# A change to a kernel

A Trainium2 kernel in raw Bass. Each change is traced through the code before it is run; then its result is given, and at the end why.

## The inputs

From the reference program:

~~~python
kernel_name = 'mk_decoder_preln_d1_seqx_r8_0a7ec4'
~~~

The reference program's inputs, by name, type and shape:

~~~text
x: float32 [8, 256, 256]
ctx_2048: float32 [8, 64, 256]
mask_1xSxS2_ff0: float32 [1, 256, 64]
L0_attn_W_in: float32 [8512, 256]
L0_attn_conv_w: float32 [4352, 1, 4]
L0_attn_conv_b: float32 [4352]
L0_attn_dt_bias: float32 [64]
L0_attn_A_log: float32 [64]
L0_attn_D_param: float32 [64]
L0_attn_norm_w: float32 [4096]
L0_attn_W_out: float32 [256, 4096]
L0_xattn_Wq: float32 [256, 2048]
L0_xattn_bq: float32 [2048]
L0_xattn_Wk: float32 [256, 512]
L0_xattn_bk: float32 [512]
L0_xattn_Wv: float32 [256, 512]
L0_xattn_bv: float32 [512]
L0_xattn_Wo: float32 [2048, 256]
L0_xattn_qn_w: float32 [128]
L0_xattn_kn_w: float32 [128]
L0_ffn_w_router: float32 [8, 256]
L0_ffn_wg: float32 [8, 640, 256]
L0_ffn_wu: float32 [8, 640, 256]
L0_ffn_wd: float32 [8, 256, 640]
L0_ffn_sg: float32 [2, 640, 256]
L0_ffn_su: float32 [2, 640, 256]
L0_ffn_sd: float32 [2, 256, 640]
~~~

## The kernel

This version passes the check below. Parts that the changes do not touch are left out, as marked.

~~~python
from contextlib import ExitStack
import concourse.bass as bass
from concourse import mybir
F32 = mybir.dt.float32
F32R = mybir.dt.float32r
I32 = mybir.dt.int32
U32 = mybir.dt.uint32
ALU = mybir.AluOpType
ACT = mybir.ActivationFunctionType
AX_X = mybir.AxisListType.X
P = 128
HID = 256
KK = HID // P
TOK = 8 * 256
NT = TOK // P
TG = 512
NG = TOK // TG
TPG = TG // P
# ... lines 19 to 44 left out
def mamba_phase(nc, xres, ident, raw, banks, scratch, tiny, xT, next_loads, keys, split, x, w_xz, w_bc, w_dt, conv_w, conv_b, dt_bias, a_log, d_param, norm_w,
# ... lines 46 to 53 left out
    CB = 2
# ... lines 55 to 59 left out
    N = NG * NCT
    XZ = 2 * KK * P
    RING = 4
    AHEAD = 3
    EARLY = 2 * TPG
# ... lines 65 to 67 left out
    with ExitStack() as ctx:
        def sb(name, shape, dt=F32):
            return ctx.enter_context(nc.sbuf_tensor("m_" + name, shape, dt))
        def sem(name):
            s = ctx.enter_context(nc.semaphore("m_" + name))
            numbers.append(s.num)
            return s
        a_dram = nc.dram_tensor("a_by_head", [NG, NH, TG], F32, kind="Internal").ap()
# ... lines 76 to 120 left out
        xn = flat[:, CB * TG:3 * CB * TG].rearrange("p (n c) -> p n c", n=EARLY)
# ... lines 122 to 131 left out
        x_loaded = [sem(f"x_loaded{g}") for g in range(NG)]
# ... lines 133 to 197 left out
        def _(sp):
# ... lines 199 to 250 left out
            for c in range(1, AHEAD):
# ... lines 252 to 257 left out
            for k in range(-2, N):
# ... lines 259 to 261 left out
                if AHEAD <= k + 4 < NCT:
# ... lines 263 to 265 left out
                if j == 24 and 0 <= g < NG - 1:
                    a_store(g + 1)
                if k == (NG - 1) * NCT + 2:
                    sp.wait_ge(w_lo_done, NCT)
                    sp.wait_ge(a_stored, 32 * NG)
                    sp.wait_ge(cb_done, BG * NG)
# ... lines 272 to 274 left out
        def _(pool):
# ... lines 276 to 312 left out
            def w_low(c):
                if c < AHEAD:
                    pool.wait_ge(w_hi_act, c + 1)
                else:
                    pool.wait_ge(w_hi_pool, c - AHEAD + 1)
# ... lines 318 to 357 left out
            for c in range(AHEAD):
# ... lines 359 to 362 left out
            w_high(AHEAD)
            w_low(AHEAD)
            for n in range(N):
# ... lines 366 to 380 left out
                if g < NG - 2:
# ... lines 382 to 384 left out
            root(NG - 1)
        @block.scalar
        def _(act):
# ... lines 388 to 467 left out
            def normalise(n):
                act.wait_ge(ln_off, n // TPG - 1)
                act.wait_ge(xT_ready, n - TPG - (TPG if n < EARLY + TPG else 0) + 1)
                act.activation(xn[:, xn_slot(n), :], xres[:, n, :], ACT.Identity, bias=mv[:, n, 1:2],
                               scale=rstd[:, n:n + 1]).then_inc(normed_late, 1)
            def prepare_next(n):
                h, j = n // NCT + 1, n % NCT
                if j in (10, 12) and h + 1 < NG:
# ... lines 476 to 493 left out
                if j in (14, 28) and h + 1 < NG:
# ... lines 495 to 566 left out
        def _(dve):
# ... lines 568 to 576 left out
            def normalise(n):
                dve.wait_ge(ln_rstd, n // TPG + 1)
                dve.tensor_scalar(xn[:, xn_slot(n), :], xres[:, n, :], mv[:, n, 0:1], rstd[:, n:n + 1],
# ... lines 580 to 695 left out
            def prepare_next(n):
                h, j = n // NCT + 1, n % NCT
                if h + 1 < NG:
# ... lines 699 to 773 left out
            for n in range(N):
                turned = n % NCT == 1 and n > 1
                more = n + 1 < N
# ... lines 777 to 780 left out
                if more:
# ... lines 782 to 785 left out
                if more:
# ... lines 787 to 795 left out
                elif more:
# ... lines 797 to 809 left out
            mean_out(NG - 1)
            add_out(NG - 1)
        @block.tensor
        def _(pe):
            def turn(n):
                if n < EARLY:
                    pe.wait_ge(normed, n + 1)
                    xn_n, ps = xn[:, n, :], tile_bank(n)
                    if n >= 4:
                        pe.wait_ge(xT_lo_done, n - 3)
                else:
                    pe.wait_ge(normed_late, n - EARLY + 1)
                    xn_n, ps = xn[:, xn_slot(n), :], tile_bank(n)
# ... lines 823 to 879 left out
            def c_times_b(h, b):
# ... lines 881 to 888 left out
                elif h + 1 < NG:
# ... lines 890 to 959 left out
            def sums(g):
                pe.wait_ge(g_summed, (g + 1) * NCT)
                if g < NG - 2:
                    pe.wait_ge(xT_lo_done, (g + 3) * TPG)
                elif g < NG - 1:
# ... lines 965 to 982 left out
            def prepare_next(n):
# ... lines 984 to 992 left out
                if j == 13 and h + 1 < NG:
# ... lines 994 to 1004 left out
                if j == 27 and h + 1 < NG:
# ... lines 1006 to 1042 left out
            sums(NG - 1)
# ... lines 1044 to 1050 left out
def cross_attention_phase(nc, xres, ident, raw, banks, xn_ffn, logits, routes, wr_parts, wq_parts, x2_loaded, k_ready, wq_split, retired, next_weights, first_dense,
# ... lines 1052 to 1057 left out
    NB = NT // mask.shape[1]
# ... lines 1059 to 1068 left out
    with ExitStack() as ctx:
        def sb(name, shape, dt=F32):
            return ctx.enter_context(nc.sbuf_tensor("a_" + name, shape, dt))
        def sem(name):
            return ctx.enter_context(nc.semaphore("a_" + name))
# ... lines 1074 to 1077 left out
        which = sb("which", [P, QUAD, LANE])
        xn = sb("xn", [P, TB, HID])
# ... lines 1080 to 1113 left out
        AHEAD = 2
        first_hi, first_lo = (sb(n, [P, AHEAD, 2, KK, P], F32R) for n in ("first_hi", "first_lo"))
# ... lines 1116 to 1188 left out
        def _(pool):
# ... lines 1190 to 1218 left out
            def first_parts():
                pool.wait_ge(first_loaded, 16)
                for it in range(AHEAD):
# ... lines 1222 to 1246 left out
        def _(act):
# ... lines 1248 to 1328 left out
            for b in range(NB):
                more = b + 1 < NB
                if more:
# ... lines 1332 to 1335 left out
                if more:
                    q_out(b + 1, 3)
                if b >= 1 and more:
                    f_high(b - 1)
                if more:
# ... lines 1341 to 1343 left out
                if more:
                    sT_copy(b + 1, 0)
                exp(b, 1)
                if more:
# ... lines 1348 to 1350 left out
                if b >= 1 and more:
# ... lines 1352 to 1355 left out
                if more:
# ... lines 1357 to 1362 left out
                if not more:
# ... lines 1364 to 1371 left out
        def _(dve):
# ... lines 1373 to 1379 left out
            def norm(b):
# ... lines 1381 to 1383 left out
                for q in range(TB):
                    t = b * TB + q
                    dve.tensor_scalar(xn[:, q, :], xres[:, t, :], mv[:, t, 0:1], rstd[:, t:t + 1],
# ... lines 1387 to 1551 left out
        def _(pe):
            def ln_T(b):
# ... lines 1554 to 1556 left out
                for q in range(TB):
                    for k in range(KK):
                        last = pe.transpose(ps_m[:, (q * KK + k) * P:(q * KK + k + 1) * P],
                                            xn[:, q, k * P:(k + 1) * P], ident)
# ... lines 1561 to 1615 left out
            def scores(b, q):
                pe.wait_ge(sT_done, (b + 1) * NU)
                if b + q > 0:
                    pe.wait_ge(scaled, b * TB + q)
                else:
                    pe.wait_ge(kT_done, NP)
                for n in range(HP):
                    at = n % 2 * TT + q * P
                    last = pe.transpose(ps_s[:, n * P:(n + 1) * P], sT[:, n // 2, at:at + P], ident)
                last.then_inc(scores_ready, 1)
# ... lines 1626 to 1660 left out
                                     stop=n == HP - 1)
                last.then_inc(out_ready, 1)
            def f_T(b):
                pe.wait_ge(f_normed, (b + 1) * TB)
                pe.wait_ge(xT_lo_done, min(b + 3, NB))
                if b + 3 > NB:
                    pe.wait_ge(q_veps, NB)
                    pe.wait_ge(logits_done, b)
                for q in range(TB):
                    for k in range(KK):
                        last = pe.transpose(ps_m[:, (q * KK + k) * P:(q * KK + k + 1) * P],
                                            xn_ffn[:, b * TB + q, k * P:(k + 1) * P], ident)
                last.then_inc(f_T_ready, 1)
            def f_logits(b):
                pe.wait_ge(f_lo_done, b + 1)
                pe.wait_ge(wr_done, 2)
                hi, lo = x2_parts(b)
                for q in range(TB):
                    ts = slice(q * P, (q + 1) * P)
                    terms = [(a[:, k, ts], w[:, k, :]) for k in range(KK)
                             for a, w in ((hi, wr_hi), (hi, wr_lo), (lo, wr_hi))]
                    for m, (a, w) in enumerate(terms):
                        last = pe.matmul(ps_m[:, q * E:(q + 1) * E], a, w, start=m == 0, stop=m == len(terms) - 1)
                last.then_inc(logits_ready, 1)
            def first_gate_up(it):
                pe.wait_ge(first_split, it + 1)
                if it == 0:
                    pe.wait_ge(first_x2, 32)
                    pe.wait_ge(sT_done, NB * NU)
                else:
                    pe.wait_ge(scaled, NT)
                banks_of = ps_q[0:2] if it == 0 else (ps_s[:, 0:TG], ps_s[:, TG:2 * TG])
                for g, (bank, ready) in enumerate(zip(banks_of, (gate_ready, up_ready))):
                    terms = [(w[:, it, g, k, :], a[:, k, 0:TG]) for k in range(KK)
                             for w, a in ((first_hi, wq_hi), (first_hi, wq_lo), (first_lo, wq_hi))]
                    for m, (w, a) in enumerate(terms):
                        last = pe.matmul(bank[:, :], w, a, start=m == 0, stop=m == len(terms) - 1)
                    last.then_inc(ready, 1)
            def values(v):
                for k in range(KK):
                    last = pe.matmul(ps_v[v], wv_sb[:, k, v * D:(v + 1) * D], cT[:, k, :], start=k == 0, stop=k == KK - 1)
                last.then_inc(v_ready, 1)
            values(0)
            values(1)
            ln_T(0)
            values(2)
            pe.wait_ge(wq_split, 2 * KK)
            for n in range(HP):
                q_pair(0, n)
                if n == 1:
                    values(3)
            for p in range(NP):
                pe.wait_ge(k_scaled, p + 1)
                pe.wait_ge(k_biased, p + 1)
                for v in range(NKV):
                    last = pe.transpose(ps_k[p][:, v * P:(v + 1) * P], k_tok[:, p, v * D:(v + 1) * D], ident)
                last.then_inc(kT_ready, 1)
            pe.wait_ge(v_done, NKV)
            pe.wait_ge(consts_done, 2 + QUAD)
            sum_squares(0)
            for n in range(HP):
                value_weights(0, n)
                if n == 1:
                    sum_T(0)
            ln_T(1)
            for i in range(NU):
                scores_T(0, i)
            scores(0, 0)
            for b in range(NB):
                more = b + 1 < NB
# ... lines 1731 to 1739 stand in the diff
                    q_pair(b + 1, 4)
                    q_pair(b + 1, 5)
                probs_T(b, 0)
                if more:
                    scores_T(b + 1, 0)
                    q_pair(b + 1, 6)
                attend(b, 0)
                if more:
                    scores_T(b + 1, 1)
                    q_pair(b + 1, 7)
# ... lines 1750 to 1756 stand in the diff
                    sum_squares(b + 1)
                    if b % 2 == 1:
                        for n in range(HP):
                            value_weights((b + 1) // 2, n)
                    scores_T(b + 1, 3)
                if b == NB - 2:
                    sum_T(b + 1)
                probs_T(b, 1)
                if more:
                    if b < NB - 2:
                        sum_T(b + 1)
                    scores(b + 1, 0)
                if b + 2 < NB:
                    ln_T(b + 2)
# ... lines 1771 to 1776 stand in the diff
            raw[:, n:n + width // P * HID].rearrange("p (i c) -> p i c", c=HID))
def ffn_phase(nc, xres, ident, raw, banks, xn, xT_parts, score, routes, wr_parts, inputs_loaded, first_dense, w_gate_up, w_down, out):
    wr_hi, wr_lo = wr_parts
    E = wr_hi.shape[-1]
    E_ALL = w_down.shape[0]
    I = w_gate_up.shape[-1]
    IT = I // P
    EPS = 1e-5
    TOP = 2
    TILES = TOP * NT + E - 1
    UNITS = NG
    HT = UNITS * IT
    CH = [(c, min(c + HID, I)) for c in range(0, I, HID)]
    NCH = len(CH)
    SLOTS = 3
    PART = 2 * KK * I
    WIDE = 2 * (PART + IT * HID)
    XR = 4
    LATE = 2
    DONE = NT - LATE
    RANKED = NT - 2 * LATE
    COMBINED = [*([t] for t in range(TPG)), [], *([t] for t in range(TPG, NT - 2)), [NT - 2, NT - 1]]
    with ExitStack() as ctx:
        def sb(name, shape, dt=F32):
            return ctx.enter_context(nc.sbuf_tensor("f_" + name, shape, dt))
        def sem(name):
            return ctx.enter_context(nc.semaphore("f_" + name))
        x_sorted = nc.dram_tensor("x_sorted", [TILES * P, HID], F32, kind="Internal").ap()
        y_sorted = nc.dram_tensor("y_sorted", [TILES * P, HID], F32, kind="Internal").ap()
        st = sb("st", [P, LATE, 6])
        mv = sb("mv", [P, LATE, 2])
        rstd = sb("rstd", [P, LATE])
        neg_half = sb("neg_half", [P, LATE])
        xT_hi, xT_lo = xT_parts
        earlier, first, both = routes
        below = sb("below", [P, P])
        counts = sb("counts", [P, 3, E])
        steps = sb("steps", [P, NT])
        tile_no = sb("tile_no", [P, TILES])
        sign = sb("sign", [P, E])
        ones = sb("ones", [P, P])
        place = sb("place", [P, TOP, NT], U32)
        table = sb("table", [P, 2 * TILES + E], I32)
        weight = sb("weight", [P, TOP, NT])
        total = sb("total", [P, NT])
        wgu_raw, wd_raw = expert_parts(raw, I)
        room = sb("room", [P, SLOTS * WIDE + 4 * I], F32R)
        parts = room[:, 0:SLOTS * WIDE].rearrange("p (s w) -> p s w", s=SLOTS)
        wgu_hi, wgu_lo = (parts[:, :, n * PART:(n + 1) * PART].rearrange("p s (g k i) -> p s g k i", g=2, k=KK)
                          for n in range(2))
        wd_hi, wd_lo = (parts[:, :, 2 * PART + n * IT * HID:2 * PART + (n + 1) * IT * HID]
                        .rearrange("p s (i c) -> p s i c", i=IT) for n in range(2))
        silu = sb("silu", [P, 2, I])
        h = sb("h", [P, 2, I])
        h_room = [room[:, (SLOTS - 1) * WIDE + n * IT * TG:(SLOTS - 1) * WIDE + (n + 1) * IT * TG] for n in range(4)]
        h_hi, h_lo = ([w.rearrange("p (i t) -> p i t", i=IT) for w in h_room[2 * n:2 * n + 2]] for n in range(2))
        t_room = [room[:, SLOTS * WIDE + n * I:SLOTS * WIDE + (n + 1) * I] for n in range(4)]
        th_hi, th_lo = ([w.rearrange("p (i t) -> p i t", i=IT) for w in t_room[2 * n:2 * n + 2]] for n in range(2))
        xg = sb("xg", [P, XR, HID])
        y = sb("y", [P, XR, HID])
        before = xg[:, 3, 0:2 * NT * E].rearrange("p (r t e) -> p r t e", r=2, t=NT)
        gT_hi = sb("gT_hi", [P, 2, KK, P], F32R)
        gT_lo = sb("gT_lo", [P, 2, KK, P], F32R)
        zeros = gT_hi[:, 0].rearrange("p k t -> p (k t)").bitcast(F32)
        ps_first, first_x2, gate_ready, up_ready = first_dense
        ps_gate, ps_up = ([ps_first[g], banks[:, g * TG:(g + 1) * TG]] for g in range(2))
        ps_gu = ps_gate + ps_up
        ps_hT = banks[:, 2 * TG:4 * TG]
        ps_gT = ctx.enter_context(nc.psum_tensor("f_ps_gT", [P, TG], F32))
        ps_y = ctx.enter_context(nc.psum_tensor("f_ps_y", [P, TG], F32))
# ... lines 1847 to 1853 stand in the diff
            sem(n) for n in ("ln_stats", "ln_aggr", "ln_veps", "ln_rstd", "normed", "xT_ready", "xT_hi_done",
                             "xT_lo_done", "consts_done"))
        (logits_ready, score_exp, route_step, chosen_done, count_ready, place_ready, table_done) = (
            sem(n) for n in ("logits_ready", "score_exp", "route_step", "chosen_done", "count_ready",
                             "place_ready", "table_done"))
        passed = sem("passed")
        w_hi_done, w_split, raw_loaded = sem("w_hi_done"), sem("w_split"), sem("raw_loaded")
        part_hi_done, part_split, counts_in = sem("part_hi_done"), sem("part_split"), sem("counts_in")
        next_hi_done, next_split = sem("next_hi_done"), sem("next_split")
        (silu_done, h_done, h_hi_done, h_lo_done, out_ready, out_added) = (
            sem(n) for n in ("silu_done", "h_done", "h_hi_done", "h_lo_done", "out_ready", "out_added"))
        (gT_ready, gT_hi_done, gT_lo_done, chunk_ready, chunk_silu, chunk_done, hT_ready, hT_hi_done, hT_lo_done,
         tiles_done, y_done, combined) = (
            sem(n) for n in ("gT_ready", "gT_hi_done", "gT_lo_done", "chunk_ready", "chunk_silu", "chunk_done",
                             "hT_ready", "hT_hi_done", "hT_lo_done", "tiles_done", "y_done", "combined"))
        AHEAD = 2
        PARTS = [*range(AHEAD, IT), *range(AHEAD)]
        PIECES = IT + 2
        FIRST_PIECE = 2 * IT - 1
        def piece(gate_up, down, n):
            if n < IT:
                return gate_up[:, :, :, n * P:(n + 1) * P]
            return down[:, 0:3, :] if n == IT else down[:, 3:IT, :]
        block = ctx.enter_context(nc.Block())
        @block.sync
        def _(sp):
            sp.wait_ge(consts_done, 1)
            sp.dma_start(x_sorted.rearrange("(t p) c -> p t c", p=P),
                         zeros.unsqueeze(1).broadcast_to([P, TILES, HID])).then_inc(cleared, 16)
            def load(t):
# ... lines 1884 to 1890 stand in the diff
                if t + XR < TILES:
                    load(t + XR)
                sp.wait_ge(y_done, t + 1)
                sp.dma_start(y_sorted[t * P:(t + 1) * P, :], y[:, t % XR, :]).then_inc(y_stored[t % XR], 16)
            out_t = out.rearrange("b (n p) c -> p (b n) c", p=P)
            for g in range(0, NT, 2):
                sp.wait_ge(out_added, NT + g + 2)
                sp.dma_start(out_t[:, g:g + 2, :], xres[:, g:g + 2, :]).then_inc(stored, 16)
            sp.wait_ge(stored, 16 * (NT // 2))
        @block.gpsimd
        def _(pool):
            pool.memset(zeros, 0.0).then_inc(consts_done, 1)
            pool.memset(neg_half[:], -0.5).then_inc(consts_done, 1)
            pool.memset(below[:], 1.0).then_inc(consts_done, 1)
            pool.memset(sign[:], 1.0).then_inc(consts_done, 1)
            pool.memset(ones[:], 1.0).then_inc(consts_done, 1)
            pool.iota(tile_no[:], pattern=[[1, TILES]], base=0, channel_multiplier=0,
                      allow_small_or_imprecise_dtypes=True).then_inc(consts_done, 1)
            pool.iota(steps[:], pattern=[[P, NT]], base=0, channel_multiplier=0,
                      allow_small_or_imprecise_dtypes=True).then_inc(consts_done, 1)
            pool.wait_ge(consts_done, 7)
            pool.memset(sign[:, 1:E:SLOTS], 1.0 - SLOTS).then_inc(consts_done, 1)
            pool.memset(steps[:, 0:1], -1.0).then_inc(consts_done, 1)
            pool.affine_select(out=below[:], in_=below[:], compare_op=ALU.is_gt, fill=0.0, base=0,
                               pattern=[[1, P]], channel_multiplier=-1).then_inc(consts_done, 1)
            pool.wait_ge(ln_aggr, 1)
            pool.tensor_scalar(rstd[:], mv[:, :, 1], EPS, 0.0, ALU.add, ALU.add).then_inc(ln_veps, 1)
            pool.wait_ge(ln_veps, 1)
            pool.tensor_tensor(rstd[:], rstd[:], neg_half[:], ALU.pow).then_inc(ln_rstd, 1)
            def w_high(j):
                for hi, src in ((wgu_hi[:, j % SLOTS], wgu_raw), (wd_hi[:, j % SLOTS], wd_raw)):
                    pool.tensor_copy(hi, src[:]).then_inc(w_hi_done, 1)
            def w_low(j):
                pool.wait_ge(w_hi_done, 2 * j - 1)
                s = j % SLOTS
                pool.tensor_tensor(wgu_lo[:, s], wgu_raw[:], wgu_hi[:, s].bitcast(F32), ALU.subtract)\
                    .then_inc(w_split, 1)
                pool.tensor_tensor(wd_lo[:, s], wd_raw[:], wd_hi[:, s].bitcast(F32), ALU.subtract)\
                    .then_inc(w_split, 1)
            def load(j):
                if j == 2:
                    pool.wait_ge(next_split, PIECES)
                else:
                    pool.wait_ge(w_split, max(2 * j - 3, 1))
                pool.dma_start(wgu_raw, w_gate_up[j]).then_inc(raw_loaded, 16)
                pool.dma_start(wd_raw, w_down[j]).then_inc(raw_loaded, 16)
            pool.wait_ge(w_hi_done, 1)
            for it in range(IT):
                last = pool.tensor_tensor(wd_lo[:, 0, it], wd_raw[:, it], wd_hi[:, 0, it].bitcast(F32), ALU.subtract)
            last.then_inc(w_split, 1)
            pool.wait_ge(part_split, IT)
            load(1)
# ... lines 1943 to 1953 stand in the diff
                    pool.wait_ge(out_ready, UNITS * TPG)
                else:
                    if j == SLOTS + 1:
                        pool.wait_ge(table_done, 2)
                    e = 2 * TILES + j - SLOTS - 1
                    ended = pool.value_load(table[0:1, e:e + 1], min_val=0, max_val=TILES)
                    wait_apart(pool, tiles_done, ended + 1, passed)
                pool.wait_ge(raw_loaded, 32 * j)
                w_high(j)
                w_low(j)
            for u in range(XR):
                pool.wait_ge(y_stored[u], 16 * len(range(u, TILES, XR)))
            for n in range(NT):
                if n and n % TPG == 0:
                    pool.wait_ge(gathered[n // TPG - 1], 16 * TOP * TPG)
                if n >= NT // TOP:
                    pool.wait_ge(combined, TOP * (n - NT // TOP + 1))
                for r in range(TOP):
                    pool.indirect_dma_start(xn[:, (TOP * n + r) % NT, :], None, y_sorted,
                                            bass.IndirectOffsetOnAxis(place[:, r, n:n + 1], 0))\
                        .then_inc(gathered[n // TPG], 16)
        @block.scalar
        def _(act):
            def next_high(n):
                if n == 0:
                    act.wait_ge(raw_loaded, 32)
                act.activation(piece(wgu_hi[:, 1], wd_hi[:, 1], n), piece(wgu_raw, wd_raw, n), ACT.Copy)\
                    .then_inc(next_hi_done, 1)
            def part_high(n):
                it = PARTS[n]
                cols = slice(it * P, (it + 1) * P)
                act.activation(wgu_hi[:, 0, :, :, cols], wgu_raw[:, :, :, cols], ACT.Copy).then_inc(part_hi_done, 1)
            def xT_high(i):
                n = DONE + i
                act.wait_ge(xT_ready, i + 1)
                act.activation(xT_hi[:, :, n * P:(n + 1) * P],
                               ps_xT[i % 2][:, 0:KK * P].rearrange("p (k t) -> p k t", k=KK),
                               ACT.Copy).then_inc(xT_hi_done, 1)
            act.wait_ge(inputs_loaded, 48)
            part_high(0)
            def dense(d):
                def to_hi(k):
                    u, it = k // IT, k % IT
                    n, unit = d * HT + k, d * UNITS + u
                    act.wait_ge(h_done, n + 1)
                    if it == 0 and u >= 2:
                        act.wait_ge(out_ready, (unit - 1) * TPG)
                    if d == 1 and k == 0:
                        act.wait_ge(tiles_done, 1 + TILES)
                    act.activation(h_hi[u % 2][:, it, :], h[:, n % 2, 0:TG], ACT.Copy).then_inc(h_hi_done, 1)
                for k in range(HT):
                    n = d * HT + k
                    act.wait_ge(gate_ready, n + 1)
                    if k >= 2:
                        act.wait_ge(h_done, n - 1)
                    elif d == 1:
                        act.wait_ge(chunk_done, NCH * TILES)
                    act.activation(silu[:, n % 2, 0:TG], ps_gate[n % 2][:, :], ACT.Silu).then_inc(silu_done, 1)
                    if k > 0:
                        to_hi(k - 1)
                    if d == 0 and k < AHEAD:
                        part_high(k + 1)
                    if d == 0 and k == AHEAD:
                        xT_high(0)
                        xT_high(1)
                        for n in range(AHEAD + 1, IT):
                            part_high(n)
                    if d == 0 and k == IT - 1:
                        act.activation(wd_hi[:, 0], wd_raw, ACT.Copy).then_inc(w_hi_done, 1)
                    if d == 0 and k == AHEAD + 1:
                        act.wait_ge(route_step, 2)
# ... lines 2025 to 2042 left out
            def hT_high(t):
# ... lines 2044 to 2048 left out
                act.activation(th_hi[t % 2], ps_hT[:, 0:I].rearrange("p (i t) -> p i t", i=IT), ACT.Copy)\
# ... lines 2050 to 2071 left out
        def _(dve):
# ... lines 2073 to 2089 left out
            def norm():
                dve.wait_ge(ln_rstd, 1)
                for n in range(DONE, NT):
                    dve.tensor_scalar(xn[:, n, :], xres[:, n, :], mv[:, n - DONE, 0:1], rstd[:, n - DONE:n - DONE + 1],
# ... lines 2094 to 2115 left out
            spread = [P, TOP, NT, E]
            held = xg[:, 0:TOP, 0:NT * E].rearrange("p r (t e) -> p r t e", t=NT)
# ... lines 2118 to 2130 left out
            def spots(so_far):
# ... lines 2132 to 2136 left out
                then(dve.tensor_tensor(prior, earlier[:], counts[:, 0, :].unsqueeze(1).broadcast_to([P, E, E]),
                                       ALU.mult))
                then(dve.tensor_reduce(counts[:, 1, :], prior, AX_X, ALU.add))
                then(dve.tensor_tensor(counts[:, 2, :], counts[:, 1, :], counts[:, 0, :], ALU.add))
                then(dve.tensor_scalar(counts[:, 1, :], counts[:, 1, :], float(P), None, ALU.mult))
                then(dve.tensor_tensor(before[:, 0], before[:, 0],
                                       counts[:, 1, :].unsqueeze(1).broadcast_to([P, NT, E]), ALU.add))
                then(dve.tensor_tensor(held, first[:], before[:, 0].unsqueeze(1).broadcast_to(spread), ALU.mult))
                spot = y[:, 2, 0:TOP * NT].rearrange("p (r t) -> p r t", r=TOP)
                then(dve.tensor_reduce(spot, held, AX_X, ALU.add))
                dve.tensor_copy(place[:], spot).then_inc(place_ready, 1)
            def tables():
                ind = y[:, 2:4, :].rearrange("p a b -> p (a b)")[:, 0:TILES * (E - 1)]\
                    .rearrange("p (t e) -> p t e", e=E - 1)
                shape = [P, TILES, E - 1]
                dve.wait_ge(place_ready, 1)
                then(dve.tensor_tensor(ind, tile_no[:].unsqueeze(2).broadcast_to(shape),
                                       counts[:, 2, 0:E - 1].unsqueeze(1).broadcast_to(shape), ALU.is_ge))
                nums = y[:, 0, 0:2 * TILES].rearrange("p (a t) -> p a t", a=2)
                then(dve.tensor_reduce(nums[:, 0], ind, AX_X, ALU.add))
                then(dve.tensor_tensor(ind, ind, sign[:, 0:E - 1].unsqueeze(1).broadcast_to(shape), ALU.mult))
                then(dve.tensor_reduce(nums[:, 1], ind, AX_X, ALU.add))
                then(dve.tensor_scalar(nums[:, 1], nums[:, 1], 1.0, None, ALU.add))
                dve.tensor_copy(table[:, 0:2 * TILES], nums.rearrange("p a t -> p (a t)")).then_inc(table_done, 1)
                dve.tensor_copy(table[:, 2 * TILES:], counts[:, 2, :]).then_inc(table_done, 1)
                mine = y[:, 0:TOP, NT * E:2 * NT * E].rearrange("p r (t e) -> p r t e", t=NT)
                then(dve.tensor_tensor(mine, first[:], score.unsqueeze(1).broadcast_to(spread), ALU.mult))
                then(dve.tensor_reduce(weight[:], mine, AX_X, ALU.add))
                then(dve.tensor_tensor(total[:], weight[:, 0], weight[:, 1], ALU.add))
                then(dve.reciprocal(total[:], total[:]))
                then(dve.tensor_tensor(weight[:], weight[:], total[:].unsqueeze(1).broadcast_to([P, TOP, NT]),
                                       ALU.mult))
            def dense(d):
                def to_lo(k):
                    u, it = k // IT, k % IT
                    n = d * HT + k
                    dve.wait_ge(h_hi_done, n + 1)
                    dve.tensor_tensor(h_lo[u % 2][:, it, :], h[:, n % 2, 0:TG],
                                      h_hi[u % 2][:, it, :].bitcast(F32), ALU.subtract).then_inc(h_lo_done, 1)
                def add(u):
                    unit = d * UNITS + u
                    for q in range(TPG):
                        t = u * TPG + q
                        dve.wait_ge(out_ready, unit * TPG + q // 2 * 2 + 2)
                        if d == 1:
                            dve.wait_ge(combined, TOP * (t + 1))
                        dve.tensor_tensor(xres[:, t, :], xres[:, t, :], ps_out[q], ALU.add).then_inc(out_added, 1)
                        if d == 0 and u == UNITS - 1 and q == 1:
                            gT_low(0)
                for u in range(UNITS):
                    for k in range(u * IT, (u + 1) * IT):
                        n = d * HT + k
                        dve.wait_ge(silu_done, n + 1)
                        dve.wait_ge(up_ready, n + 1)
                        if k >= 2:
                            dve.wait_ge(h_lo_done, n - 1)
                        elif d == 1:
                            dve.wait_ge(hT_ready, TILES)
                        dve.tensor_tensor(h[:, n % 2, 0:TG], silu[:, n % 2, 0:TG], ps_up[n % 2][:, :], ALU.mult)\
                            .then_inc(h_done, 1)
                        if k > 0:
                            to_lo(k - 1)
                        if d == 0 and k == 0:
                            norm()
                        if d == 0 and k < AHEAD:
                            part_low(k + 1)
                        if d == 0 and k == AHEAD:
                            xT_low(0)
                            xT_low(1)
                            for n in range(AHEAD + 1, IT):
# ... lines 2207 to 2219 stand in the diff
                                combine(t)
                    if u == UNITS - 1:
                        to_lo(HT - 1)
                    if u > 0:
                        add(u - 1)
                    if d == 0 and u == 2:
                        tables()
                add(UNITS - 1)
            def combine(n):
                if n % TPG == 0:
                    dve.wait_ge(gathered[n // TPG], 16 * TOP * TPG)
                dve.wait_ge(out_added, n + 1)
                for r in range(TOP):
                    dve.wait_ge(combined, TOP * n + r)
                    dve.scalar_tensor_tensor(out=xres[:, n, :], in0=xn[:, (TOP * n + r) % NT, :],
                                             scalar=weight[:, r, n:n + 1], in1=xres[:, n, :],
                                             op0=ALU.mult, op1=ALU.add).then_inc(combined, 1)
            def gT_low(t):
                dve.wait_ge(gT_hi_done, t + 1)
                dve.tensor_tensor(gT_lo[:, t % 2], ps_gT[:, 0:KK * P].rearrange("p (k t) -> p k t", k=KK),
                                  gT_hi[:, t % 2].bitcast(F32), ALU.subtract).then_inc(gT_lo_done, 1)
            def products(t, c):
                i0, i1 = CH[c]
                m = NCH * t + c
                if c == 0 and t >= 2:
                    dve.wait_ge(hT_ready, t - 1)
                dve.wait_ge(chunk_silu, m + 1)
                dve.tensor_tensor(h[:, t % 2, i0:i1], silu[:, t % 2, i0:i1],
                                  ps_gu[m % 4][:, i1 - i0:2 * (i1 - i0)], ALU.mult).then_inc(chunk_done, 1)
            def hT_low(t):
                dve.wait_ge(hT_hi_done, t + 1)
                dve.tensor_tensor(th_lo[t % 2], ps_hT[:, 0:I].rearrange("p (i t) -> p i t", i=IT),
                                  th_hi[t % 2].bitcast(F32), ALU.subtract).then_inc(hT_lo_done, 1)
            dense(0)
            for t in range(TILES + 1):
                if t < TILES:
                    products(t, 0)
                if t >= 1:
                    hT_low(t - 1)
                if t < TILES:
                    for c in range(1, NCH):
                        products(t, c)
                if t + 1 < TILES:
                    gT_low(t + 1)
            dense(1)
        @block.tensor
        def _(pe):
            pe.sem_inc(tiles_done, 1)
            def transposes(i):
                n = DONE + i
                pe.wait_ge(normed, i + 1)
                for k in range(KK):
                    last = pe.transpose(ps_xT[i % 2][:, k * P:(k + 1) * P], xn[:, n, k * P:(k + 1) * P], ident)
                last.then_inc(xT_ready, 1)
            def late_logits():
                pe.wait_ge(xT_lo_done, LATE)
                for n in range(DONE, NT):
                    ts = slice(n * P, (n + 1) * P)
                    terms = [(a[:, k, ts], w[:, k, :]) for k in range(KK)
                             for a, w in ((xT_hi, wr_hi), (xT_hi, wr_lo), (xT_lo, wr_hi))]
                    for m, (a, w) in enumerate(terms):
                        last = pe.matmul(ps_logit[:, n - DONE, :], a, w, start=m == 0, stop=m == len(terms) - 1)
                last.then_inc(logits_ready, 1)
            def dense(d):
                s = (E_ALL - 1) * d % SLOTS
                def gate_up(u):
                    ts = slice(u * TG, (u + 1) * TG)
                    if d == 0 and u == 0:
                        pe.wait_ge(first_x2, 32)
                    if d == 0 and u == 1:
                        pe.wait_ge(inputs_loaded, 48)
                    if d == 0 and u == UNITS - 1:
                        pe.wait_ge(xT_lo_done, LATE)
                    for it in range(AHEAD if d == 0 and u == 0 else 0, IT):
                        k = u * IT + it
                        n = d * HT + k
                        if d == 0 and u < 2:
                            pe.wait_ge(part_split, PARTS.index(it) + 1)
                        for g, (bank, free, ready) in enumerate(((ps_gate, silu_done, gate_ready),
                                                                 (ps_up, h_done, up_ready))):
                            if k >= 2:
                                pe.wait_ge(free, n - 1)
                            elif d == 1:
                                pe.wait_ge(chunk_done, NCH * TILES)
                            cols = slice(it * P, (it + 1) * P)
                            terms = [(w[:, s, g, k, cols], a[:, k, ts]) for k in range(KK)
                                     for w, a in ((wgu_hi, xT_hi), (wgu_hi, xT_lo), (wgu_lo, xT_hi))]
                            for m, (w, a) in enumerate(terms):
                                last = pe.matmul(bank[n % 2][:, :], w, a, start=m == 0, stop=m == len(terms) - 1)
                            last.then_inc(ready, 1)
                        if d == 0 and k == AHEAD:
                            transposes(0)
# ... lines 2312 to 2318 stand in the diff
                    pe.wait_ge(h_lo_done, d * HT + (u + 1) * IT)
                    if d == 0 and u == 0:
                        pe.wait_ge(w_split, 1)
                        pe.wait_ge(counts_in, 1)
                    for q in range(TPG):
                        if u > 0:
                            pe.wait_ge(out_added, (unit - 1) * TPG + q // 2 * 2 + 2)
                        elif d == 1:
                            pe.wait_ge(hT_lo_done, TILES)
                        terms = [(a[:, it, q * P:(q + 1) * P], w[:, s, it, :]) for it in range(IT)
                                 for a, w in ((h_hi[u % 2], wd_hi), (h_hi[u % 2], wd_lo), (h_lo[u % 2], wd_hi))]
                        for m, (a, w) in enumerate(terms):
                            last = pe.matmul(ps_out[q], a, w, start=m == 0, stop=m == len(terms) - 1)
                        last.then_inc(out_ready, 1)
                        if d == 0 and u == UNITS - 1 and q == 1:
                            gT(0)
                if d == 1:
                    pe.wait_ge(w_split, 2 * E_ALL - 3)
                for u in range(UNITS):
                    gate_up(u)
                    if u > 0:
                        down(u - 1)
                down(UNITS - 1)
            def counts_before():
                pe.wait_ge(chosen_done, 1)
                pe.wait_ge(consts_done, 10)
                chosen = both[:].rearrange("p t e -> p (t e)")
                pe.matmul(ps_hT[:, 0:P], below[:], chosen, start=True, stop=True)
                pe.matmul(ps_hT[:, P:2 * P], ones[:], chosen, start=True, stop=True).then_inc(count_ready, 1)
            def gT(t):
                pe.wait_ge(xg_loaded[t % XR], 16 * (t // XR + 1))
                if t >= 1:
                    pe.wait_ge(gT_lo_done, t)
                for k in range(KK):
                    last = pe.transpose(ps_gT[:, k * P:(k + 1) * P], xg[:, t % XR, k * P:(k + 1) * P], ident)
                last.then_inc(gT_ready, 1)
            at, of = {}, {}
            def slot(t):
                return pe.value_load(table[0:1, TILES + t:TILES + t + 1], min_val=0, max_val=SLOTS - 1)
            def expert(t):
                return pe.value_load(table[0:1, t:t + 1], min_val=0, max_val=E - 1)
            def expert_ready(t):
                pe.wait_ge(w_split, of[t] * 2 + 1)
                pe.wait_ge(gT_lo_done, t + 1)
            def chunk(t, c, at):
                i0, i1 = CH[c]
                m = NCH * t + c
                if m >= 4:
                    pe.wait_ge(chunk_done, m - 3)
                else:
                    pe.wait_ge(h_done, HT)
                terms = [(a[:, t % 2, k, :], w[:, bass.ds(at, 1), :, k, i0:i1].rearrange("p a g i -> p (a g) i"))
                         for k in range(KK)
                         for w, a in ((wgu_hi, gT_hi), (wgu_hi, gT_lo), (wgu_lo, gT_hi))]
                for q, (a, w) in enumerate(terms):
                    last = pe.matmul(ps_gu[m % 4][:, 0:2 * (i1 - i0)], a, w, start=q == 0, stop=q == len(terms) - 1)
                last.then_inc(chunk_ready, 1)
            def hT(t):
                pe.wait_ge(chunk_done, NCH * (t + 1))
                if t >= 1:
                    pe.wait_ge(hT_lo_done, t)
                else:
                    pe.wait_ge(out_added, UNITS * TPG)
                for it in range(IT):
                    last = pe.transpose(ps_hT[:, it * P:(it + 1) * P], h[:, t % 2, it * P:(it + 1) * P], ident)
                last.then_inc(hT_ready, 1)
            def tile_down(t, at):
                pe.wait_ge(hT_lo_done, t + 1)
                if t >= 1:
                    pe.wait_ge(y_done, t)
                terms = [(a[t % 2][:, it, :], w[:, bass.ds(at, 1), it, :].rearrange("p a c -> p (a c)"))
                         for it in range(IT) for a, w in ((th_hi, wd_hi), (th_hi, wd_lo), (th_lo, wd_hi))]
# ... lines 2391 to 2519 left out
~~~

## The check

Each version is built for the chip and then run in the instruction-level simulator with its race detector on. The run must end, and the outputs must be finite and agree with the reference within bounds. A version can fail by a data race, a semaphore race, a deadlock, NaN or inf, wrong values, a read of memory that it has not written, or a refusal by the build. The simulator fills memory that was never written with NaN and refuses most reads of bytes that still belong to an earlier tile.

## Change 1, to the kernel above

~~~diff
--- before.py
+++ after.py
@@ -1731,9 +1731,9 @@
                 if more:
                     for n in range(4):
                         q_pair(b + 1, n)
-                else:
+                scores(b, 1)
+                if not more:
                     first_gate_up(0)
-                scores(b, 1)
                 if b >= 1 and more:
                     f_T(b - 1)
                 if more:
@@ -1750,7 +1750,6 @@
                 if b >= 1 and more:
                     f_logits(b - 1)
                 if not more:
-                    first_gate_up(1)
                     f_T(b - 1)
                 if more:
                     scores_T(b + 1, 2)
@@ -1771,6 +1770,7 @@
                 if not more:
                     f_logits(b - 1)
                 attend(b, 1)
+            first_gate_up(1)
 def expert_parts(raw, width):
     n = 2 * KK * width
     return (raw[:, 0:n].rearrange("p (g k i) -> p g k i", g=2, k=KK),
@@ -1847,7 +1847,8 @@
         ps_out = [ps_hT[:, q * HID:(q + 1) * HID] for q in range(TPG)]
         ps_xT = (ps_gT, ps_y)
         ps_logit = ps_hT[:, 0:LATE * E].rearrange("p (t e) -> p t e", t=LATE)
-        cleared, scattered, stored = (sem(n) for n in ("cleared", "scattered", "stored"))
+        cleared, stored = sem("cleared"), sem("stored")
+        scattered = [sem(f"scattered{n}") for n in range(TPG)]
         xg_loaded, y_stored = ([sem(f"{n}{u}") for u in range(XR)] for n in ("xg_loaded", "y_stored"))
         gathered = [sem(f"gathered{g}") for g in range(NG)]
         (ln_stats, ln_aggr, ln_veps, ln_rstd, normed, xT_ready, xT_hi_done, xT_lo_done, consts_done) = (
@@ -1884,7 +1885,8 @@
                 if t >= XR:
                     sp.wait_ge(gT_ready, t - XR + 1)
                 sp.dma_start(xg[:, t % XR, :], x_sorted[t * P:(t + 1) * P, :]).then_inc(xg_loaded[t % XR], 16)
-            sp.wait_ge(scattered, 16 * TOP * NT)
+            for n in range(TPG):
+                sp.wait_ge(scattered[n], 16 * TOP * NG)
             for t in range(XR):
                 load(t)
             for t in range(TILES):
@@ -1943,11 +1945,11 @@
             pool.wait_ge(cleared, 16)
             pool.wait_ge(place_ready, 1)
             for n in range(NT):
-                if n and n % TPG == 0:
-                    pool.wait_ge(scattered, 16 * TOP * n)
+                if n >= TPG:
+                    pool.wait_ge(scattered[n % TPG], 16 * TOP * (n // TPG))
                 for r in range(TOP):
                     pool.indirect_dma_start(x_sorted, bass.IndirectOffsetOnAxis(place[:, r, n:n + 1], 0),
-                                            xn[:, n, :], None).then_inc(scattered, 16)
+                                            xn[:, n, :], None).then_inc(scattered[n % TPG], 16)
             for j in range(2, E_ALL):
                 load(j)
                 if j <= SLOTS:
@@ -2207,13 +2209,12 @@
                                 part_low(n)
                         if d == 0 and k == AHEAD + 1:
                             logits_in()
-                        if d == 0 and k == AHEAD + 2:
                             choices()
                         if d == 0 and 0 <= k - 1 - FIRST_PIECE < PIECES:
                             next_low(k - 1 - FIRST_PIECE)
-                        if d == 0 and k == AHEAD + IT - 1:
+                        if d == 0 and k == IT:
                             so_far = places()
-                        if d == 0 and k == AHEAD + IT:
+                        if d == 0 and k == IT + 1:
                             spots(so_far)
                         if d == 1 and k >= HT - NT:
                             for t in COMBINED[k - HT + NT]:
@@ -2312,7 +2313,7 @@
                             transposes(1)
                         if d == 0 and k == AHEAD + 1:
                             late_logits()
-                        if d == 0 and k == AHEAD + IT - 1:
+                        if d == 0 and k == IT:
                             counts_before()
                 def down(u):
                     unit = d * UNITS + u
~~~

### Trace

1. The hunks in order:
 - Attention PE, last `b`: `scores(b, 1)` now precedes `first_gate_up(0)` (banks `ps_q[0:2]`).
 - `first_gate_up(1)` (banks `ps_s[:, 0:TG]` and `ps_s[:, TG:2 * TG]`) moves from before `f_T(b - 1)` to after the whole `b` loop.
 - FFN: `scattered` becomes four semaphores.
 - SP's one wait on it becomes four.
 - Pool's batch wait becomes a rolling one, and each scatter increments `scattered[n % TPG]`.
 - DVE: `choices()` moves from k=AHEAD+2=4 to k=3. `places()` moves from IT+1 to IT, and `spots` from IT+2 to IT+1.
 - PE: `counts_before()` moves from IT+1 to IT. It writes `ps_hT[:, 0:2P]`.

2. Can the `scores(b, 1)` swap make a cycle? NT=2048/128=16. `scores_ready` and `scaled` are indexed by `b * TB + q`, so NT=NB*TB. `scores(NB-1, 1)` waits `sT_done` NB*NU and `scaled` NT-1. The latter is the scaling of the preceding scores(NB-1, 0), already issued on PE. `first_gate_up(0)` waits `first_split` 1, `first_x2` 32 and `sT_done` NB*NU. None of the printed waits for scores needs `gate_ready`. Bringing scores forward drops no wait, because every wait sits inside its own function. The swap closes.

3. Could `first_gate_up(1)` meet other data in `ps_s` at its new place? It waits `scaled` NT, after both halves of the last scores were consumed. Its result had to survive in `ps_s` from the old place to the FFN, where `ps_gate` and `ps_up` take `banks[:, g*TG:(g+1)*TG]` for odd n. Work between the old and new places therefore did not write those columns in the passing code. Moving the writer past it adds no overwrite. Its SBUF inputs are `first_hi`, `first_lo` and `wq_hi/wq_lo[:, k, 0:TG]`. The FFN reads the first group's x2 under the same `first_x2` wait, though the line that ties `wq_hi` to `xT_hi` is left out. No printed line overwrites these inputs in between.

4. Is PE's last `out_ready` increment, in `attend`, now too early as a sign that PE has finished reading `first_hi`? The new matmuls come after it. Storage under the attention `ExitStack` may be reused by the FFN. The FFN Pool begins with `pool.memset(zeros, 0.0)` and `pool.memset(below[:], 1.0)` with no wait, so the phase is separated from attention by something other than `out_ready`. That boundary line is not printed. Nothing printed uses `out_ready` to free the first-weight buffers. The step stays a modest residual.

5. Does any consumer need `gate_ready` 2 before PE reaches the new place? FFN ACT waits `gate_ready` n+1. At n=0 that is 1, from `first_gate_up(0)`; at n=1 it is 2. PE reaches `first_gate_up(1)` after `f_T`, `f_logits` and `attend`, whose waits (`xT_lo_done`, `q_veps`, `logits_done`, `f_lo_done` among them) are attention work. PE increments in order 1, 2, then the FFN continues from `it` = AHEAD. This closes for the printed waits. ACT's attention tail, lines 1364 to 1371, is left out.

6. Do the scatter counts agree? TOP=2, TPG=4, NG=4. For n=0..3 there is no wait, and each semaphore receives 2 × 16 = 32. At n=4 Pool waits `scattered[0]` ≥ 32*1, and exactly those two DMAs have been issued on it. At n=9 it waits `scattered[1]` ≥ 64, from n=1 and 5. At n=15 it waits `scattered[3]` ≥ 96, from 3, 7 and 11. SP's totals are 16*2*4=128 per semaphore, which all four tiles give in full. The Trainium skill's page on DMA warns that two DMAs in flight on one semaphore can fill an intermediate count. Here every Pool wait equals all that was issued on that semaphore, so no later DMA can help to meet it. It closes exactly.

7. Are the rolling scatters newly racing? Eight indirect writes into `x_sorted` were already in flight inside one batch, and there are at most eight now (n=4 may join 1..3). `place` gives one destination per routed token and rank, so rows are distinct. `xn[:, n, :]` is only read. `cleared` is still waited first. The gathers that later overwrite `xn` come after `y_stored`, which follows SP's four waits, so the read-then-write order survives. No printed line still uses the plain name as a semaphore.

8. Three more semaphores are allocated. The Trainium skill gives 256 per core. The printed FFN list is about sixty, and the outer total is not printed. No sign of exhaustion appears.

9. Does `choices()` at k=3 deadlock with ACT? ACT at k=3 does `silu(3)`, `to_hi(2)`, then `act.wait_ge(route_step, 2)`. DVE at k=3 does h(3), `to_lo(2)` (needs `h_hi_done` 3, given before ACT's wait) and `logits_in()`. In the old code DVE's k=4 began with `silu_done` 5, which ACT gives only after that `route_step` wait. So `route_step` 2 is reached by the end of `logits_in` and does not depend on `choices`. `choices` then presumably waits `score_exp`, whose ACT line follows in the omitted part of the k=AHEAD+1 block. PE must have issued `late_logits` at k=3, as before. No cycle is seen. `choices` was not tied to h(4): its printed products `both` and `first` are routing tensors.

10. Do the count matmuls fit at k=IT? PE finishes gate_up for k=IT and waits `chosen_done` 1, from DVE k=3, and `consts_done` 10, Pool's 7+3 increments. It then writes `ps_hT[:, 0:256]`. The earlier user `ps_logit` was read by `logits_in`, before `choices` on DVE, so `chosen_done` orders it. `down(0)` still follows gate_up(1) and waits `counts_in` 1 before it overwrites `ps_hT`.

11. DVE at k=IT does h(IT), from PE's matmuls issued before `counts_before`, and `to_lo(IT-1)`, then `places()`. The count matmuls need nothing from DVE after k=3. PE's gate_up for k=IT+1 waits `h_done` IT, already given. `so_far` is set at k=IT and used at IT+1, both in u=1 with IT≥4 (`down[:, 3:IT, :]`). `next_low` starts at k=2*IT, so it does not cross. `before` in `xg[:, 3]` and `y` are not loaded by SP until the scatters end, and these need `place_ready`. `tables()` stays at u=2, after `spots`.

12. Weighing: no certain fault emerges. The riskiest new access is the late `first_gate_up(1)` write to `ps_s`, closed by `pe.wait_ge(scaled, NT)`, with its inputs resting on the unseen phase boundary. The earlier `counts_before` write is closed by `chosen_done` and `counts_in`. The forecast is that the version passes, with doubt left in the omitted ACT and DVE bodies.

Verdict before the run: it passes the check (chance of passing: 81 in 100).

### Result

The version passed the check. It also gave the right result on a Trainium2 chip.

## Why change 1 passed

A near version failed with a semaphore race:

~~~text
SemaphoreRace: Pool (I-17098) waits for semaphore $196 f_scattered >= 32, which can be met by Pool (I-17074) (incremented it to 16), Pool (I-17077) (incremented it to 32) and also by Pool (I-17092) (incremented it to 112), Pool (I-17095) (incremented it to 128): on hardware the wait may pass after either.
~~~

From that version to this one:

~~~diff
--- before.py
+++ after.py
@@ -1848,5 +1848,6 @@
         ps_xT = (ps_gT, ps_y)
         ps_logit = ps_hT[:, 0:LATE * E].rearrange("p (t e) -> p t e", t=LATE)
-        cleared, scattered, stored = (sem(n) for n in ("cleared", "scattered", "stored"))
+        cleared, stored = sem("cleared"), sem("stored")
+        scattered = [sem(f"scattered{n}") for n in range(TPG)]
         xg_loaded, y_stored = ([sem(f"{n}{u}") for u in range(XR)] for n in ("xg_loaded", "y_stored"))
         gathered = [sem(f"gathered{g}") for g in range(NG)]
@@ -1885,5 +1886,6 @@
                     sp.wait_ge(gT_ready, t - XR + 1)
                 sp.dma_start(xg[:, t % XR, :], x_sorted[t * P:(t + 1) * P, :]).then_inc(xg_loaded[t % XR], 16)
-            sp.wait_ge(scattered, 16 * TOP * NT)
+            for n in range(TPG):
+                sp.wait_ge(scattered[n], 16 * TOP * NG)
             for t in range(XR):
                 load(t)
@@ -1945,8 +1947,8 @@
             for n in range(NT):
                 if n >= TPG:
-                    pool.wait_ge(scattered, 16 * TOP * (n - TPG + 1))
+                    pool.wait_ge(scattered[n % TPG], 16 * TOP * (n // TPG))
                 for r in range(TOP):
                     pool.indirect_dma_start(x_sorted, bass.IndirectOffsetOnAxis(place[:, r, n:n + 1], 0),
-                                            xn[:, n, :], None).then_inc(scattered, 16)
+                                            xn[:, n, :], None).then_inc(scattered[n % TPG], 16)
             for j in range(2, E_ALL):
                 load(j)
~~~

The place most likely to break was Pool's change from a batch wait to a rolling wait on scatters. The near version kept one `scattered` semaphore and waited `16 * TOP * (n - TPG + 1)`, which is 32 at n=4. By then n=0..3 had issued 8 DMAs, worth 128. The message says the wait for 32 can be met by the increments to 16 and 32, and also by those to 112 and 128. These are likely the pairs of n=0 and n=3, since it gives ids and not tiles.

The DMA page of the Trainium skill states the rule: DMAs finish independently, so an intermediate count on a shared semaphore does not say which has landed.

Here `scattered[n % TPG]` takes 2 DMAs per use. The wait `16 * TOP * (n // TPG)` is 32 at n=4, 64 at n=9 and 96 at n=15, each time everything issued on that semaphore. No later increment can stand in, because it is issued after the wait. SP's four waits for 128 cover all 32 scatters.

The moved `first_gate_up(1)` keeps `pe.wait_ge(scaled, NT)`, and `counts_before` still waits `chosen_done`.

The trace in hindsight. The forecast was right. Step 6 decided it: its counts 32, 64, 96 and 128 are correct, and it names the rule the near version broke.
Step 11 has a slip: "`before` in `xg[:, 3]` and `y` are not loaded by SP". SP never loads `y`; it only stores from it to `y_sorted`, after `y_done`. The conclusion stands for `xg`.
Steps 4, 5, 9 and the input part of step 3 rest on left-out lines: the phase boundary, ACT's attention tail, and the bodies of `choices` and `logits_in`. Step 8 lacks the outer semaphore total. The pass settles these for the check, and the chip gave the right result.

To carry over. When a batch wait on DMA completions becomes a rolling one, check that each wait equals everything issued so far on that semaphore, or that the increments it does not count are ordered after those it counts; otherwise an intermediate count on a shared semaphore does not identify the oldest DMA.
